# A change to a kernel

A Trainium2 kernel in raw Bass. Each change is traced through the code before it is run; then its result is given, and at the end why.

## The inputs

From the reference program:

~~~python
kernel_name = 'mk_seq_preln_d2_jaxref_r8_07df1a'
~~~

The reference program's inputs, by name, type and shape:

~~~text
L0_attn_x: float32 [4, 1024, 256]
L0_attn_W_Q: float32 [256, 256]
L0_attn_W_K: float32 [256, 256]
L0_attn_W_V: float32 [256, 256]
L0_attn_W_O: float32 [256, 256]
L0_ffn_gate_w: float32 [32, 256]
L0_ffn_gate_bias: float32 [32]
L0_ffn_fc1_w: float32 [128, 256]
L0_ffn_fc2_w: float32 [256, 128]
L0_ffn_w1: float32 [32, 128, 128]
L0_ffn_w2: float32 [32, 128, 128]
L0_ffn_shared_up_w: float32 [512, 256]
L0_ffn_shared_down_w: float32 [256, 512]
L1_attn_slope_rate: float32 [16, 1, 1]
L1_attn_w_qkv: float32 [256, 6144]
L1_attn_w_gate: float32 [256, 2048]
L1_attn_w_out: float32 [2048, 256]
L1_attn_rms_weight: float32 [2048]
L1_ffn_gate_weight: float32 [128, 256]
L1_ffn_gate_up_proj: float32 [48, 192, 256]
L1_ffn_down_proj: float32 [48, 256, 96]
L1_ffn_old_to_new: int32 [128]
~~~

## The kernel

This version passes the check below. Parts that the changes do not touch are left out, as marked.

~~~python
import itertools
from contextlib import ExitStack
import concourse.bass as bass
from concourse import mybir
F32 = mybir.dt.float32
F32R = mybir.dt.float32r
BF16 = mybir.dt.bfloat16
U32 = mybir.dt.uint32
I32 = mybir.dt.int32
ALU = mybir.AluOpType
ACT = mybir.ActivationFunctionType
AX = mybir.AxisListType
P = 128
D = 256
KD = D // P
BATCH, SEQ = 4, 1024
T = BATCH * SEQ
TILES = T // P
CHUNK = 512
CHUNKS = T // CHUNK
TPC = CHUNK // P
NEG = -1.0e30
CREDIT = 4
def done(step):
    return step + 1 + CREDIT
class Phase:
# ... lines 27 to 35 left out
    def sb(self, name, shape, dt=F32):
        return self.ctx.enter_context(self.nc.sbuf_tensor(f"{self.name}_{name}", shape, dt))
    def ps(self, name, shape, dt=F32):
        return self.ctx.enter_context(self.nc.psum_tensor(f"{self.name}_{name}", shape, dt))
    def sem(self, name):
        self.owned.append(self.nc.alloc_semaphore(f"{self.name}_{name}"))
        return self.owned[-1]
    def sems(self, names):
        return [self.sem(n) for n in names.split()]
    def block(self):
        return self.ctx.enter_context(self.nc.Block())
def give_credit(eng, *sems):
    for s in sems:
        eng.sem_inc(s, CREDIT)
# ... lines 50 to 52 left out
def transpose_phase(nc, name, SRC, XH, XL, ident, norm, normed=None, prefetch=(), x_in=(),
                    stored_before=()):
    with Phase(nc, name) as ph:
# ... lines 56 to 60 left out
        rows = ph.sb("rows", [P, 2, TPC, D])
        tr = ph.ps("tr", [P, 2, KD, CHUNK])
# ... lines 63 to 69 left out
        def _(dve):
# ... lines 71 to 90 left out
            def make_low(g):
                dve.wait_ge(high_ready, g + 1)
                cols = slice(g * CHUNK, (g + 1) * CHUNK)
                nc.vector.tensor_tensor(XL[:, :, cols], tr[:, g % 2], XH[:, :, cols].bitcast(F32),
                                        ALU.subtract).then_inc(low_ready, 1)
# ... lines 96 to 151 left out
        def _(sp):
            for to, source in prefetch:
                sp.dma_start(to, source).then_inc(fetched, 16)
            if normed is not None:
                sp.sem_inc(stored0, 16)
                sp.sem_inc(stored1, 16)
                with sp.Fori(0, CHUNKS // 2) as i:
                    for u in range(2):
                        g = i * 2 + u
                        sp.wait_ge(rows_ready, done(g))
                        sp.dma_start(normed[bass.ds(g * CHUNK, CHUNK), 0:D].rearrange("(t p) n -> p t n", p=P),
                                     rows[:, u]).then_inc((stored0, stored1)[u], 16)
# ... lines 164 to 166 left out
                sp.wait_ge(fetched, 16 * len(prefetch))
            for sem in stored_before:
                sp.wait_ge(sem, 16)
# ... lines 170 to 182 stand in the diff
    loads = []
# ... lines 184 to 190 stand in the diff
def attention_inputs_phase(nc, a, x, X, raw, q_parts, k_parts, v_rows, QR, KR, V, ident, identb, mask_q):
    R, G8 = 2 * KD, CHUNKS
    with Phase(nc, "inp") as ph:
# ... lines 194 to 198 left out
        rstd = ph.sb("rstd", [P, TILES])
        shift = ph.sb("shift", [P, TILES])
# ... lines 201 to 218 stand in the diff
        XN = TILES // len(x_in)
        HALVES = [(w, m) for w in range(2) for m in range(KD)]
# ... lines 221 to 223 left out
        def cols_of(g):
            return slice(g * TPC, (g + 1) * TPC)
        @block.sync
        def _(sp):
            first_unit = unit_loads(0, q_parts, k_parts, v_rows, QR, KR, V)
            src = x.rearrange("(t p) n -> p t n", p=P)
            for g, part_in in enumerate(x_in):
                sp.dma_start(X[:, XN * g:XN * (g + 1), :], src[:, XN * g:XN * (g + 1), :]).then_inc(part_in, 16)
                if g == 0:
                    for n, w in enumerate(("Q", "K", "V")):
                        sp.dma_start(raw[:, :, n, :], a[f"L0_attn_W_{w}"].rearrange("(k p) n -> p k n", p=P))\
                            .then_inc(w_in, 16)
            for g in range(CHUNKS):
                for r, (w, m) in enumerate(HALVES):
                    t = g * TPC + r
                    sp.wait_ge(v_copied, t + 1)
                    sp.dma_start(v_rows[:, t * P:(t + 1) * P, :].rearrange("g p n -> p g n"),
# ... lines 241 to 252 stand in the diff
            for r in range(R):
                sp.wait_ge(stored[r], 16 * CHUNKS)
                sp.wait_ge(v_stored[r], 16 * CHUNKS)
            sp.wait_ge(unit_in, 16 * NLOAD)
        @block.gpsimd
        def _(pool):
            nc.gpsimd.memset(ident[:], 0.0).then_inc(pool_set, 1)
            nc.gpsimd.memset(mask_q[:], 0.0).then_inc(pool_set, 1)
            nc.gpsimd.memset(vt[:], 0.0).then_inc(pool_set, 1)
            pool.wait_ge(pool_set, 3)
            nc.gpsimd.affine_select(out=ident[:], in_=ident[:], compare_op=ALU.not_equal, fill=1.0, base=0,
                                    pattern=[[-1, P]], channel_multiplier=1).then_inc(ident_ready, 1)
            nc.gpsimd.memset(vt[:, :, :, AD:AD + 1], 1.0).then_inc(v_set, 1)
            nc.gpsimd.affine_select(out=mask_q[:], in_=mask_q[:], compare_op=ALU.is_ge, fill=NEG, base=0,
# ... lines 267 to 280 stand in the diff
            def roots(g):
                act.wait_ge(var_ready, g + 1)
# ... lines 283 to 291 left out
            def make_high(g):
                if g >= 2:
                    act.wait_ge(projected, (g - 1) * R)
                    act.wait_ge(v_proj, (g - 1) * TPC)
                act.wait_ge(transposed, g + 1)
                nc.scalar.activation(XH[:, g % 2], TR[:], ACT.Copy).then_inc(high_ready, 1)
            def top_part(g, r):
                n = g * R + r
                if g:
# ... lines 301 to 310 stand in the diff
                if g:
                    act.wait_ge(v_stored[j], 16 * g)
                nc.scalar.activation(vt[:, j, :, 0:AD], PV[:, j % 2, 0:D].rearrange("p (h d) -> p h d", d=AD), ACT.Copy)\
                    .then_inc(v_copied, 1)
# ... lines 315 to 318 left out
            nc.scalar.activation(WH[:], raw[:], ACT.Copy).then_inc(wh_ready, 1)
# ... lines 320 to 322 left out
            for g in range(CHUNKS):
# ... lines 324 to 326 left out
                    make_high(g + 1)
                top_part(g, 0)
# ... lines 329 to 342 stand in the diff
                if g % (XN // TPC) == 0:
                    dve.wait_ge(x_in[g // (XN // TPC)], 16)
                for t in tiles_of(g):
                    nc.vector.bn_stats(stats[:, t, :], X[:, t, :]).then_inc(stats_ready, 1)
# ... lines 347 to 358 left out
            def make_low(g):
                dve.wait_ge(high_ready, g + 1)
                nc.vector.tensor_tensor(XL[:, g % 2], TR[:], XH[:, g % 2].bitcast(F32), ALU.subtract)\
                    .then_inc(low_ready, 1)
# ... lines 363 to 373 stand in the diff
            scales(1)
            dve.wait_ge(wh_ready, 1)
            nc.vector.tensor_tensor(WL[:], raw[:], WH[:].bitcast(F32), ALU.subtract).then_inc(wl_ready, 1)
# ... lines 377 to 388 left out
        def _(pe):
            def turn_over(g):
# ... lines 391 to 393 left out
                for k in range(KD):
                    for j in range(TPC):
                        ins = nc.tensor.transpose(TR[:, k, j * P:(j + 1) * P], rows[:, g % 2, j, k * P:(k + 1) * P],
                                                  ident[:])
                ins.then_inc(transposed, 1)
# ... lines 399 to 407 stand in the diff
                        ins = nc.tensor.matmul(PQ[:, r], W[:, k, w, m * P:(m + 1) * P], xs[:, g % 2, k],
                                               start=(s == 0), stop=(s == 3 * KD - 1))
                        s += 1
                ins.then_inc(projected, 1)
            def project_values(g, j):
                t = g * TPC + j
                if t >= 2:
                    pe.wait_ge(v_copied, t - 1)
# ... lines 416 to 421 left out
                ins.then_inc(v_proj, 1)
# ... lines 423 to 432 left out
def score_phase(nc, q_parts, k_parts, v_rows, max_rows, QR, KR, V, AO, ident, identb, mask_q, slope, decays, kdec,
                bdec):
    QT = SEQ // P
    SCALE = 1.0 / float(AD) ** 0.5
    PIECES = []
# ... lines 438 to 447 stand in the diff
    def layout(half, group):
        at, out = 0, []
        for kt in group:
            q0, n = span(half, kt)
            out.append((kt, q0, n, at))
            at += n
        return out, at
    STEPS = [(half, g) for half in range(2) for g in range(len(GROUPS[half]))]
    NSTEPS = len(STEPS)
    NS = NSTEPS * HG
    NP = len(PIECES)
    HALF0 = len(GROUPS[0])
    LAST_OF = (HALF0 - 1, NSTEPS - 1)
    def diagonals(s):
        half, g = STEPS[s]
# ... lines 463 to 480 stand in the diff
        pos_i = ph.sb("pos_i", [P, 3, LBLK], I32)
        pos = ph.sb("pos", [P, 3, LBLK])
# ... lines 483 to 505 stand in the diff
        block = ph.block()
        def landed(n):
            return 16 * NLOAD * (n // SLOTS + (n % SLOTS > 0))
        @block.sync
        def _(sp):
            sp.sem_inc(m_out, 16)
            def load(n):
                for to, source in unit_loads(n, q_parts, k_parts, v_rows, QR, KR, V):
# ... lines 514 to 523 stand in the diff
            maxima(0)
            for n in range(UNITS):
                if n + 3 < UNITS:
                    sp.wait_ge(pe_pv, done(n * NSTEPS - 1))
                    load(n + 3)
                if n + 1 < UNITS:
                    maxima(n + 1)
                if n == 0:
                    sp.wait_ge(tab_ready, LH)
                    sp.dma_start(decays.rearrange("h p w l -> p h w l"), tab[:]).then_inc(tab_stored, 16)
# ... lines 534 to 547 stand in the diff
            pool.wait_ge(iota_ready, 3)
            nc.gpsimd.tensor_scalar(pos[:], pos_i[:], 0.0, None, ALU.max).then_inc(pos_ready, 1)
            pool.wait_ge(slope_in, 16)
            nc.gpsimd.tensor_scalar(nslopes[:], slopes[:], -1.0, None, ALU.mult).then_inc(pos_ready, 1)
            for h in range(LH):
# ... lines 553 to 559 stand in the diff
                top = pm[:, w, :, :, 0].rearrange("p h t -> p t h")
                minus = minus_one[:].rearrange("p (o l) -> p o l", o=1).to_broadcast([P, QT, HG])
                nc.gpsimd.tensor_tensor(mx[:], top, minus, ALU.mult).then_inc(mx_done, 1)
                pool.wait_ge(m_tr, done(n - 1))
# ... lines 564 to 574 stand in the diff
                for at in diagonals(s):
                    part = PR[:, (n * NSTEPS + s) % BUFS, :, at:at + P]
                    nc.gpsimd.affine_select(out=part, in_=part, compare_op=ALU.is_ge, fill=0.0, base=0,
                                            pattern=[[0, HG], [1, P]], channel_multiplier=-1).then_inc(pool_cut, 1)
            max_parts(0)
            cut_future(0, 0)
            for n in range(UNITS):
# ... lines 582 to 588 stand in the diff
                            cut_future(n + 1, 0)
        @block.tensor
        def _(pe):
            give_credit(pe, pe_m, m_tr, pe_s, pe_pv, pe_ot)
            def max_piece(count):
                n, p = divmod(count, NP)
# ... lines 595 to 633 stand in the diff
                if g == 0:
                    pe.wait_ge(act_o, done(2 * n + half - 1))
                pe.wait_ge(act_p, done(n * NS + (s + 1) * HG - 1))
                if CUTS[s]:
                    pe.wait_ge(pool_cut, done(n * NCUTS + sum(CUTS[:s + 1]) - 1))
                items, _ = layout(half, GROUPS[half][g])
                last = s == LAST_OF[half]
                for j, (kt, q0, nq, at) in enumerate(items):
                    for h in range(HG):
                        ins = nc.tensor.matmul(PV[VW * h:VW * (h + 1), q0:q0 + nq], V[:, u, kt, h, :],
                                               PR[:, st % BUFS, h, at:at + nq], start=(g == 0 and j == 0),
# ... lines 645 to 663 stand in the diff
                        scores(n, *part)
                    elif kind == "S" and n + 1 < UNITS:
                        scores(n + 1, 0, part[1])
                    elif kind == "V":
                        values(n, *part)
                    elif kind == "M":
                        max_piece((n + 1) * NP + SHIFT + part[0])
                    elif kind == "R" and n + 1 < UNITS:
                        max_rows_out(n + 1)
                    elif kind == "O":
                        outputs(n, *part)
        @block.scalar
# ... lines 676 to 689 stand in the diff
                nc.scalar.activation(OS[:], PV[:], ACT.Copy).then_inc(act_o, 1)
# ... lines 691 to 697 stand in the diff
                    .then_inc(tab_exp, 1)
# ... lines 699 to 706 stand in the diff
                        exps(n, *part)
                    elif kind == "S" and n + 1 < UNITS:
                        exps(n + 1, 0, part[1])
                    elif kind == "V" and part[0] in LAST_OF:
                        copy_out(n, LAST_OF.index(part[0]))
                    elif kind == "R" and n + 1 < UNITS:
                        max_row(n + 1)
        @block.vector
        def _(dve):
            give_credit(dve, dve_m, pm_done, dve_rc, dve_o)
            def max_piece(count):
# ... lines 718 to 730 stand in the diff
                w = n % 2
                dve.wait_ge(dve_m, done((n + 1) * NP - 1))
# ... lines 733 to 739 stand in the diff
                b, hg = n // (AH // HG), n % (AH // HG)
                dst = AO[:, b * QT + half * TPC:b * QT + (half + 1) * TPC, hg * HG * AD:(hg + 1) * HG * AD]
                nc.vector.tensor_tensor(dst.rearrange("p t (h d) -> p t h d", d=AD), tr[:, :, :, 0:AD],
                                        rc[:].to_broadcast([P, TPC, HG, AD]), ALU.mult).then_inc(dve_o, 1)
            for count in range(NP + SHIFT):
                max_piece(count)
            for n in range(UNITS):
                for kind, part in TURN:
                    if kind == "M":
                        max_piece((n + 1) * NP + SHIFT + part[0])
# ... lines 750 to 764 stand in the diff
        AO = held.enter_context(nc.sbuf_tensor("AO", [P, TILES, D], F32, side="right"))
        score_phase(nc, q_parts, k_parts, v_rows, max_rows, QR, KR, V, AO, ident, identb, mask_q,
# ... lines 767 to 773 left out
def front_phase(nc, a, AO, X, LH, LL, first_w, roots, ident, out, odd, rows):
    E, G, N = EXPERTS, GROUPS_E, PER_GROUP
    TAKEN = -3.0e38
    STEPS = CHUNKS + 2
    BT = 2 * TPC
    BG = BT * G
    with Phase(nc, "front") as ph:
# ... lines 781 to 805 left out
        scores = ph.sb("scores", [P, 2, BT, E])
# ... lines 807 to 821 left out
        top = ph.sb("top", [P, BT, 8])
# ... lines 823 to 828 left out
        TR = ph.ps("TR", [P, KD, CHUNK])
# ... lines 830 to 832 left out
        (wo_in, wu_in, wg_in, down_in, bias_in, first_in, zeroed, cleared, woh_ready, wol_ready, wh_ready, wl_ready,
         gh_ready, gl_ready) = ph.sems(
            "wo_in wu_in wg_in down_in bias_in first_in zeroed cleared woh_ready wol_ready wh_ready wl_ready "
            "gh_ready gl_ready")
        (pe_a, act_ah, dve_al, pe_p, dve_p, stats_ready, mv_ready, var_ready, std_ready, rstd_ready, scale_ready,
         lines_ready, pe_n, act_xh, dve_xl, pe_l, act_lh, dve_ll, pe_h, act_r, act_su, pe_s, dve_s) = ph.sems(
            "pe_a act_ah dve_al pe_p dve_p stats_ready mv_ready var_ready std_ready rstd_ready scale_ready "
            "lines_ready pe_n act_xh dve_xl pe_l act_lh dve_ll pe_h act_r act_su pe_s dve_s")
        (pe_g, act_sig, pe_sc, act_sc, chain, positive, rooted, roots_ready, pe_ro, act_ro, stored0, stored1) = ph.sems(
            "pe_g act_sig pe_sc act_sc chain positive rooted roots_ready pe_ro act_ro stored0 stored1")
        stored = (stored0, stored1)
# ... lines 844 to 849 left out
        def _(sp):
# ... lines 851 to 860 left out
            sp.dma_start(out[T:T + SPARE, :], zero[:, 0:D]).then_inc(cleared, 16)
            sp.dma_start(rows[T:T + SPARE, :], zero[:]).then_inc(cleared, 16)
            blank = zero[:, 0:D].rearrange("p (o n) -> p o n", o=1)
            sp.dma_start(odd[0:BLANKS * SPARE, :].rearrange("(t p) n -> p t n", p=SPARE),
                         blank.to_broadcast([SPARE, BLANKS, D])).then_inc(cleared, 16)
# ... lines 866 to 1095 left out
        def _(dve):
# ... lines 1097 to 1109 left out
            def low(g):
# ... lines 1111 to 1241 left out
def experts_phase(nc, X, LH, LL, roots, views, wraw, fc2, W1H, W1L, W2H, W2L):
    E = EXPERTS
    AHEAD = 4
    QE = 4
    NQ = E // QE
    BUFS = 4
    COPY_AT, OUT_AFTER, ADD_AT = 2, (4, 7), (7, 10)
    with Phase(nc, "experts") as ph:
# ... lines 1250 to 1274 left out
        def _(sp):
            def load(g, q):
                src = roots[bass.ds(g, 1), q * QE:(q + 1) * QE, :].rearrange("o e n -> o (e n)")
# ... lines 1278 to 1300 left out
        def _(dve):
# ... lines 1302 to 1316 left out
            def low(g, e):
# ... lines 1318 to 1337 left out
        def _(pool):
            give_credit(pool, pool_hl)
            def low(g, e):
# ... lines 1341 to 1348 left out
            def weight_high(w, e):
                raw, landed, count = part(w, e)
                pool.wait_ge(landed, count)
                nc.gpsimd.tensor_scalar(HIGH[w][:, e:e + HALF, :], raw, 1.0, None, ALU.mult).then_inc(pool_wh, 1)
            def weight_low(w, e):
                raw, landed, count = part(w, e)
# ... lines 1355 to 1468 left out
def latent_moe_layer(nc, a, X, AO, held, ident, out, odd, rows):
    with ExitStack() as c:
# ... lines 1471 to 1474 left out
        roots = nc.dram_tensor("B_roots", (CHUNKS, EXPERTS, CHUNK), F32, kind="Internal").ap()
# ... lines 1476 to 1483 left out
def linear_attention_phase(nc, X, XH, XL, ident, raw, wo_raw, dec_in, w_qkv, w_gate, w_out, rms_w, decays, kdec, bdec,
# ... lines 1485 to 1489 left out
    with Phase(nc, "lin") as ph:
# ... lines 1491 to 1515 left out
        S = ph.ps("S", [P, B4, P])
        KT = ph.ps("KT", [P, B4, P])
        O = ph.ps("O", [P, B4, P])
# ... lines 1519 to 1618 left out
        def _(act):
# ... lines 1620 to 1627 left out
            def queries(n, u):
# ... lines 1629 to 1790 left out
        def _(dve):
# ... lines 1792 to 1810 left out
            def add_output(i, c):
                for half in range(2):
                    dve.wait_ge(pe_out[half], done(i))
                    dve.wait_ge(dve_acc[half], done(i - 1))
                    dst = acc_v[:, 2 * half:2 * half + 2, c, :]
# ... lines 1816 to 1880 left out
def linear_attention_layer(nc, a, X, ident, decays, kdec, bdec, acc, rs, gate, o2n, x_rows, x_first):
    with ExitStack() as c:
        XH = c.enter_context(nc.sbuf_tensor("C_XH", [P, KD, T], F32R))
        XL = c.enter_context(nc.sbuf_tensor("C_XL", [P, KD, T], F32R))
        raw = c.enter_context(nc.sbuf_tensor("C_w", [P, 4, KD, 2 * P], F32))
# ... lines 1886 to 1898 left out
KEPT, OLD, WIDTH, CAP, TOP_D = 48, 128, 96, 96, 8
BLANKS = (T + 96) // 96
ROW = D + KEPT
SLOTS = 8
JOINS = 4
def ranking_phase(nc, raw, o2n, x_rows, x_first, acc, rs, ident, rows, out, idx):
    HI, LO = CAP // 8, 8
    EG = KEPT // 8
# ... lines 1907 to 1909 left out
    with Phase(nc, "rank") as ph:
# ... lines 1911 to 1940 left out
        top = ph.sb("top", [P, TILES, 8])
# ... lines 1942 to 1949 left out
        before = ph.sb("before", [P, 2, KEPT], BF16)
# ... lines 1951 to 1958 left out
        parts = ph.sb("parts", [CAP, EG, 2, LO])
# ... lines 1960 to 1963 left out
        tr = ph.ps("tr", [P, KD, CHUNK])
# ... lines 1965 to 1967 left out
        SL = ph.ps("SL", [CAP, 2, CHUNK])
# ... lines 1969 to 1978 left out
        (dve_picked, dve_parts, dve_value, dve_spread, pe_idx, dve_unused, x_ready, stored, slots_set) = ph.sems(
            "dve_picked dve_parts dve_value dve_spread pe_idx dve_unused x_ready stored slots_set")
        block = ph.block()
        STEPS = CHUNKS + 5
# ... lines 1983 to 2077 left out
        def _(pe):
# ... lines 2079 to 2090 left out
            for i in range(STEPS):
# ... lines 2092 to 2114 left out
                if g is not None:
# ... lines 2116 to 2122 left out
                    for j in range(TPC - 1):
                        here = sel[:, b, j:j + 1, :].to_broadcast([P, TPC - 1 - j, KEPT])
                        nc.tensor.matmul(POS[:, (j + 1) * KEPT:COLS], eighths[:], here, start=False, stop=False,
                                         skip_group_check=True)
# ... lines 2127 to 2139 left out
                if g is not None:
# ... lines 2141 to 2143 left out
                    for t in range(TPC):
                        for m in range(EG):
                            at = t * KEPT + m * 8
# ... lines 2147 to 2155 left out
        def _(act):
# ... lines 2157 to 2177 left out
            for i in range(STEPS):
# ... lines 2179 to 2196 left out
                if g is not None:
# ... lines 2198 to 2203 left out
                    for j in range(TPC):
                        part = slice(j * KEPT, (j + 1) * KEPT)
                        ins = nc.scalar.activation(BB[:, g % 3, LO:2 * LO, part], B[:, g % 2, :, part], ACT.Copy,
                                                   scale=float((g * TPC + j) * P))
# ... lines 2208 to 2220 left out
        def _(dve):
# ... lines 2222 to 2339 left out
            for half, (m0, m1) in enumerate(((0, 4), (4, EG))):
                n = m1 - m0
                src = SL[:, half, 0:n * P].rearrange("p (x e) -> p x e", e=8)
# ... lines 2343 to 2359 left out
def kept_experts_phase(nc, a, rows, out, odd, idx, ident):
    gu = a["L1_ffn_gate_up_proj"]
    dn = a["L1_ffn_down_proj"]
    S = SLOTS
    with Phase(nc, "kept") as ph:
# ... lines 2365 to 2393 left out
        def _(pool):
# ... lines 2395 to 2419 left out
            parts = T // JOINS
# ... lines 2421 to 2500 left out
def build_program(nc, a, out):
    x = a["L0_attn_x"].rearrange("b s d -> (b s) d")
    with ExitStack() as ctx:
        def keep(name, shape, dt=F32):
            return ctx.enter_context(nc.sbuf_tensor(name, shape, dt))
        X = keep("X", [P, TILES, D])
        x_at = nc.sbuf_base - TILES * D * 4
        ident = keep("ident", [P, P])
# ... lines 2509 to 2511 left out
        rows = nc.dram_tensor("token_rows", (T + SPARE, ROW), F32, kind="Internal").ap()
        odd = nc.dram_tensor("odd_sums", (T + SPARE, D), F32, kind="Internal").ap()
        held = ExitStack()
        AO = attention_layer(nc, a, x, X, held, ident, decays, kdec, bdec)
# ... lines 2516 to 2527 left out
SPARE = 96
# ... lines 2529 to 2547 left out
~~~

## The check

Each version is built for the chip and then run in the instruction-level simulator with its race detector on. The run must end, and the outputs must be finite and agree with the reference within bounds. A version can fail by a data race, a semaphore race, a deadlock, NaN or inf, wrong values, a read of memory that it has not written, or a refusal by the build. The simulator fills memory that was never written with NaN and refuses most reads of bytes that still belong to an earlier tile.

## Change 1, to the kernel above

~~~diff
--- before.py
+++ after.py
@@ -170,13 +170,15 @@
 AH, AD = 16, 16
 HG = 4
 UNITS = BATCH * AH // HG
-TERMS = 3
-QK_TERMS = ((0, 0), (0, 1), (1, 0), (1, 1), (0, 2), (2, 0))
+PAIRS = HG // 2
+TERMS = 2
+QK_TERMS = ((0, 0), (0, 1), (1, 0))
 ROWS_QK = len(QK_TERMS) * AD
 ROWS_ALL = ROWS_QK + TERMS
+LANE = P // 2
 VW = 32
 UNIT_SLOTS = 4
-NLOAD = 2 * len(QK_TERMS) + 1
+NLOAD = 2 * 2 * len(QK_TERMS) + 1
 UNIT_AT = SEQ // CHUNK + 1
 def unit_loads(n, q_parts, k_parts, v_rows, QR, KR, V):
     b, hg, u = n // (AH // HG), n % (AH // HG), n % UNIT_SLOTS
@@ -184,7 +186,10 @@
     for j, (tq, tk) in enumerate(QK_TERMS):
         for parts, t, dst in ((q_parts, tq, QR), (k_parts, tk, KR)):
             src = parts[t, hg * HG * AD:(hg + 1) * HG * AD, b * SEQ:(b + 1) * SEQ]
-            loads.append((dst[j * AD:(j + 1) * AD, u], src.rearrange("(h d) n -> d h n", d=AD)))
+            by_lane = src.rearrange("(r c d) n -> c d r n", c=2, d=AD)
+            for c in range(2):
+                at = c * LANE + j * AD
+                loads.append((dst[at:at + AD, u].bitcast(F32), by_lane[c]))
     loads.append((V[:, u].rearrange("p t h d -> p t (h d)"),
                   v_rows[hg, b * SEQ:(b + 1) * SEQ, :].rearrange("(t p) n -> p t n", p=P)))
     return loads
@@ -201,18 +206,17 @@
         rows = ph.sb("rows", [P, 2, TPC, D])
         XH = ph.sb("XH", [P, 2, KD, CHUNK], F32R)
         XL = ph.sb("XL", [P, 2, KD, CHUNK], F32R)
-        parts = ph.sb("parts", [P, R, TERMS, CHUNK], BF16)
-        rest = ph.sb("rest", [P, R, CHUNK])
+        parts = ph.sb("parts", [P, R, TERMS, CHUNK], F32R)
         vt = ph.sb("vt", [P, TPC, AH, VW])
         TR = ph.ps("TR", [P, KD, CHUNK])
         PQ = ph.ps("PQ", [P, R, CHUNK])
         PV = ph.ps("PV", [P, 2, CHUNK])
         (w_in, unit_in, pool_set, ident_ready, pool_sel, identb_ready, v_set, stats_ready, mv_ready, var_ready,
          std_ready, rstd_ready, scale_ready, rows_ready, transposed, high_ready, low_ready, wh_ready, wl_ready,
-         projected, top, rest_ready, mid_dve, mid_act, low, v_proj, v_copied) = ph.sems(
+         projected, top, low, v_proj, v_copied, lane_rows) = ph.sems(
             "w_in unit_in pool_set ident_ready pool_sel identb_ready v_set stats_ready mv_ready var_ready "
             "std_ready rstd_ready scale_ready rows_ready transposed high_ready low_ready wh_ready wl_ready "
-            "projected top rest_ready mid_dve mid_act low v_proj v_copied")
+            "projected top low v_proj v_copied lane_rows")
         x_in = [ph.sem(f"x_in{g}") for g in range(4)]
         stored = [ph.sem(f"stored{r}") for r in range(R)]
         v_stored = [ph.sem(f"v_stored{j}") for j in range(TPC)]
@@ -241,12 +245,13 @@
                                  vt[:, r].rearrange("p (g h) d -> p g (h d)", g=AH // HG)).then_inc(v_stored[r], 16)
                     sp.wait_ge(low, g * R + r + 1)
                     sp.dma_start((q_parts, k_parts)[w][:, m * P:(m + 1) * P, g * CHUNK:(g + 1) * CHUNK]
-                                 .rearrange("t p n -> p t n"), parts[:, r]).then_inc(stored[r], 16)
+                                 .rearrange("t p n -> p t n"), parts[:, r].bitcast(F32)).then_inc(stored[r], 16)
                     k = (g - UNIT_AT) * R + r
                     if 0 <= k < NLOAD:
                         to, source = first_unit[k]
                         sp.dma_start(to, source).then_inc(unit_in, 16)
                 if g == UNIT_AT - 1:
+                    sp.wait_ge(lane_rows, 2)
                     for r in range(R):
                         sp.wait_ge(stored[r], 16 * SEQ // CHUNK)
                         sp.wait_ge(v_stored[r], 16 * SEQ // CHUNK)
@@ -267,14 +272,8 @@
                                     pattern=[[-1, P]], channel_multiplier=1).then_inc(pool_sel, 1)
             pool.wait_ge(ident_ready, 1)
             nc.gpsimd.tensor_scalar(identb[:], ident[:], 1.0, None, ALU.mult).then_inc(identb_ready, 1)
-            for n in range(CHUNKS * R):
-                r = n % R
-                pool.wait_ge(rest_ready, n + 1)
-                if r % 2:
-                    pool.wait_ge(mid_act, n // 2 + 1)
-                else:
-                    pool.wait_ge(mid_dve, n // 2 + 1)
-                nc.gpsimd.tensor_tensor(parts[:, r, 2], rest[:, r], parts[:, r, 1], ALU.subtract).then_inc(low, 1)
+            for c in range(2):
+                nc.gpsimd.memset(KR[c * LANE + 32:(c + 1) * LANE].bitcast(F32), 1.0).then_inc(lane_rows, 1)
         @block.scalar
         def _(act):
             act.preload_act_table(ACT.Sqrt)
@@ -301,10 +300,6 @@
                     act.wait_ge(stored[r], 16 * g)
                 act.wait_ge(projected, n + 1)
                 nc.scalar.activation(parts[:, r, 0], PQ[:, r], ACT.Copy).then_inc(top, 1)
-            def middle_part(g, r):
-                n = g * R + r
-                act.wait_ge(rest_ready, n + 1)
-                nc.scalar.activation(parts[:, r, 1], rest[:, r], ACT.Copy).then_inc(mid_act, 1)
             def copy_values(g, j):
                 t = g * TPC + j
                 act.wait_ge(v_proj, t + 1)
@@ -329,14 +324,12 @@
                 copy_values(g, 0)
                 top_part(g, 1)
                 copy_values(g, 1)
-                middle_part(g, 1)
                 top_part(g, 2)
                 copy_values(g, 2)
                 if g + 2 < CHUNKS:
                     make_rows(g + 2)
                 top_part(g, 3)
                 copy_values(g, 3)
-                middle_part(g, 3)
         @block.vector
         def _(dve):
             def variances(g):
@@ -363,11 +356,10 @@
             def remainder(g, r):
                 n = g * R + r
                 if g:
-                    dve.wait_ge(low, n - R + 1)
+                    dve.wait_ge(stored[r], 16 * g)
                 dve.wait_ge(top, n + 1)
-                nc.vector.tensor_tensor(rest[:, r], PQ[:, r], parts[:, r, 0], ALU.subtract).then_inc(rest_ready, 1)
-                if r % 2 == 0:
-                    nc.vector.tensor_tensor(parts[:, r, 1], PQ[:, r], parts[:, r, 0], ALU.subtract).then_inc(mid_dve, 1)
+                nc.vector.tensor_tensor(parts[:, r, 1], PQ[:, r], parts[:, r, 0].bitcast(F32), ALU.subtract)\
+                    .then_inc(low, 1)
             variances(0)
             scales(0)
             variances(1)
@@ -399,9 +391,7 @@
             def project(g, r):
                 w, m = HALVES[r]
                 if g:
-                    pe.wait_ge(rest_ready, (g - 1) * R + r + 1)
-                    if r % 2 == 0:
-                        pe.wait_ge(mid_dve, ((g - 1) * R + r) // 2 + 1)
+                    pe.wait_ge(low, (g - 1) * R + r + 1)
                 s = 0
                 for W, xs in ((WH, XH), (WH, XL), (WL, XH)):
                     for k in range(KD):
@@ -438,10 +428,10 @@
     for t in range(QT):
         for k0 in range(0, (t + 1) * P, CHUNK):
             nk = min(CHUNK, (t + 1) * P - k0)
-            nh = {1: 4, 2: 2}.get(nk // P, 1)
-            PIECES += [(t, k0, nk, h0, nh) for h0 in range(0, HG, nh)]
+            np = PAIRS if nk * PAIRS <= CHUNK else 1
+            PIECES += [(t, k0, nk, p0, np) for p0 in range(0, PAIRS, np)]
     GROUPS = ([[0], [1, 3], [2]], [[4], [5, 7], [6], [0], [1], [2], [3]])
-    BUFS, RING = 4, 3
+    BUFS, RING, BANKS = 4, 3, 2
     def span(half, kt):
         q0 = max(0, kt * P - half * CHUNK)
         return q0, CHUNK - q0
@@ -463,18 +453,30 @@
         return [at for kt, q0, nq, at in layout(half, GROUPS[half][g])[0] if half * CHUNK + q0 == kt * P]
     CUTS = [len(diagonals(s)) for s in range(NSTEPS)]
     NCUTS = sum(CUTS)
-    SHIFT = 20
+    SHIFT = 12
     SLOTS = UNIT_SLOTS
-    ORDER = ("S1.0 S1.1 M M S1.2 S1.3 S2.0 M M S2.1 V0 S2.2 M S2.3 S3.0 M S3.1 S3.2 M M S3.3 M S4.0 M "
-             "S4.1 V1 V2 M S4.2 S4.3 M S5.0 M M V3 S5.1 M S5.2 S5.3 M S6.0 M S6.1 M S6.2 M S6.3 V4 M M "
-             "M S7.0 S7.1 M S7.2 V5 R M S7.3 M M S8.0 M S8.1 M V6 M S8.2 M S8.3 M O0 S9.0 M S9.1 V7 V8 "
-             "M S9.2 M S9.3 M S10.0 M S10.1 V9 M S10.2 M S10.3 O1")
+    ORDER = ("S1.0 M S1.1 V0 S2.0 M S2.1 M S3.0 M M S3.1 V1 S4.0 M V2 M S4.1 M S5.0 M S5.1 V3 S6.0 M M S6.1 V4 "
+             "R M S7.0 M V5 S7.1 M S8.0 M V6 S8.1 M V7 S9.0 M M S9.1 V8 S10.0 O0 M V9 S10.1 M O1")
     TURN = []
     for word in ORDER.split():
         kind, part = word[0], [int(x) for x in word[1:].split(".") if x]
         if kind == "M":
             part = [sum(k == "M" for k, _ in TURN)]
         TURN.append((kind, part))
+    max_uses = [("M", c) for c in range(NP + SHIFT)]
+    exp_uses = [("R", 0)] + [("S", 2 * p + c) for p in range(PAIRS) for c in range(2)]
+    for n in range(UNITS):
+        for kind, part in TURN:
+            if kind == "M" and (n + 1) * NP + SHIFT + part[0] < UNITS * NP:
+                max_uses.append(("M", (n + 1) * NP + SHIFT + part[0]))
+            elif kind == "O":
+                max_uses.append(("O", 2 * n + part[0]))
+            elif kind == "S" and n * NSTEPS + part[0] < UNITS * NSTEPS:
+                exp_uses += [("S", n * NS + part[0] * HG + 2 * part[1] + c) for c in range(2)]
+            elif kind == "R" and n + 1 < UNITS:
+                exp_uses.append(("R", n + 1))
+    max_slot = {use: k for k, use in enumerate(max_uses)}
+    exp_slot = {use: k for k, use in enumerate(exp_uses)}
     with Phase(nc, "score") as ph:
         slopes = ph.sb("slopes", [P, LH])
         nslopes = ph.sb("nslopes", [P, LH])
@@ -483,23 +485,20 @@
         tab = ph.sb("tab", [P, LH, 2, LBLK])
         pm = ph.sb("pm", [P, 2, HG, QT, 2])
         mx = ph.sb("mx", [P, QT, HG])
-        mrest = ph.sb("mrest", [P, QT, HG])
-        mparts = ph.sb("mparts", [P, QT, TERMS, HG], BF16)
-        mrow = ph.sb("mrow", [TERMS * HG, SEQ], BF16)
+        mparts = ph.sb("mparts", [P, QT, TERMS, HG], F32R)
+        mrow = ph.sb("mrow", [QT * TERMS * HG, P], F32R)
         PR = ph.sb("PR", [P, BUFS, HG, CHUNK])
         OS = ph.sb("OS", [P, CHUNK])
         rc = ph.sb("rc", [P, TPC, HG, 1])
         minus_one = ph.sb("minus_one", [P, HG])
-        SM = ph.ps("SM", [P, RING, CHUNK])
+        SM = ph.ps("SM", [P, BANKS, 2, CHUNK])
         SE = ph.ps("SE", [P, RING, CHUNK])
         PV = ph.ps("PV", [P, CHUNK])
-        TR = ph.ps("TR", [P, CHUNK])
-        TRB = TR[:].bitcast(BF16)
         loaded = [ph.sem(f"loaded{u}") for u in range(SLOTS)]
         m_in = [ph.sem(f"m_in{u}") for u in range(SLOTS)]
-        (ones_set, rows_set, pe_m, dve_m, pm_done, mx_done, mh, mr1, mm, ml, m_tr, m_row, m_out,
+        (ones_set, pe_m, dve_m, pm_done, mx_done, mh, ml, m_tr, m_row, m_out,
          pe_s, act_p, pool_cut, pe_pv, act_o, pe_ot, dve_rc, dve_o) = ph.sems(
-            "ones_set rows_set pe_m dve_m pm_done mx_done mh mr1 mm ml m_tr m_row m_out "
+            "ones_set pe_m dve_m pm_done mx_done mh ml m_tr m_row m_out "
             "pe_s act_p pool_cut pe_pv act_o pe_ot dve_rc dve_o")
         (slope_in, iota_ready, pos_ready, tab_exp, tab_ready, tab_stored) = ph.sems(
             "slope_in iota_ready pos_ready tab_exp tab_ready tab_stored")
@@ -514,10 +513,13 @@
                     sp.dma_start(to, source).then_inc(loaded[n % SLOTS], 16)
             def maxima(n):
                 sp.wait_ge(m_row, done(n))
-                sp.dma_start(max_rows, mrow[:]).then_inc(m_out, 16)
+                sp.dma_start(max_rows, mrow[:].bitcast(F32)).then_inc(m_out, 16)
                 sp.wait_ge(m_out, (n + 2) * 16)
-                sp.dma_start(QR[ROWS_QK:ROWS_ALL, n % SLOTS], max_rows.rearrange("(t h) n -> t h n", t=TERMS))\
-                    .then_inc(m_in[n % SLOTS], 16)
+                by_lane = max_rows.rearrange("(t a r c) n -> c a r t n", t=QT, a=TERMS, r=PAIRS)
+                for c in range(2):
+                    for r in range(PAIRS):
+                        sp.dma_start(QR[c * LANE + ROWS_QK:c * LANE + ROWS_ALL, n % SLOTS, r]
+                                     .bitcast(F32).rearrange("a (t n) -> a t n", t=QT), by_lane[c, :, r]).then_inc(m_in[n % SLOTS], 16)
             sp.dma_start(slopes[:], slope.rearrange("(o h) -> o h", o=1).to_broadcast([P, LH])).then_inc(slope_in, 16)
             for n in range(1, 3):
                 load(n)
@@ -534,14 +536,11 @@
             sp.wait_ge(tab_stored, 16)
             for u in range(SLOTS):
                 sp.wait_ge(loaded[u], landed(UNITS - SLOTS + u))
-                sp.wait_ge(m_in[u], 16 * (UNITS // SLOTS))
+                sp.wait_ge(m_in[u], 32 * PAIRS * (UNITS // SLOTS))
         @block.gpsimd
         def _(pool):
             nc.gpsimd.memset(minus_one[:], -1.0).then_inc(ones_set, 1)
             pool.wait_ge(ones_set, 1)
-            for u in range(SLOTS):
-                nc.gpsimd.memset(KR[ROWS_QK:P, u], 1.0).then_inc(rows_set, 1)
-                pool.wait_ge(rows_set, u + 1)
             nc.gpsimd.iota(pos_i[:, 0, :], [[1, LBLK]], base=1, channel_multiplier=0).then_inc(iota_ready, 1)
             nc.gpsimd.iota(pos_i[:, 1, :], [[1, LBLK]], base=0, channel_multiplier=-1).then_inc(iota_ready, 1)
             nc.gpsimd.iota(pos_i[:, 2, :], [[0, LBLK]], base=LBLK - 1, channel_multiplier=-1).then_inc(iota_ready, 1)
@@ -553,7 +552,7 @@
                 pool.wait_ge(tab_exp, h + 1)
                 nc.gpsimd.affine_select(out=tab[:, h, 1, :], in_=tab[:, h, 1, :], compare_op=ALU.is_ge, fill=0.0,
                                         base=0, pattern=[[1, LBLK]], channel_multiplier=-1).then_inc(tab_ready, 1)
-            give_credit(pool, mx_done, mh, mr1, mm, ml, pool_cut)
+            give_credit(pool, mx_done, mh, ml, pool_cut)
             def max_parts(n):
                 w = n % 2
                 pool.wait_ge(pm_done, done(n))
@@ -564,11 +563,7 @@
                 nc.gpsimd.tensor_tensor(mparts[:, :, 0, :], top, minus, ALU.mult).then_inc(mh, 1)
                 pool.wait_ge(mx_done, done(n))
                 pool.wait_ge(mh, done(n))
-                nc.gpsimd.tensor_tensor(mrest[:], mx[:], mparts[:, :, 0, :], ALU.subtract).then_inc(mr1, 1)
-                nc.gpsimd.tensor_tensor(mparts[:, :, 1, :], mx[:], mparts[:, :, 0, :], ALU.subtract).then_inc(mm, 1)
-                pool.wait_ge(mr1, done(n))
-                pool.wait_ge(mm, done(n))
-                nc.gpsimd.tensor_tensor(mparts[:, :, 2, :], mrest[:], mparts[:, :, 1, :], ALU.subtract)\
+                nc.gpsimd.tensor_tensor(mparts[:, :, 1, :], mx[:], mparts[:, :, 0, :].bitcast(F32), ALU.subtract)\
                     .then_inc(ml, 1)
             def cut_future(n, s):
                 pool.wait_ge(act_p, done(n * NS + (s + 1) * HG - 1))
@@ -582,7 +577,7 @@
                 for kind, part in TURN:
                     if kind == "M" and part[0] == NP - SHIFT and n + 1 < UNITS:
                         max_parts(n + 1)
-                    if kind == "S" and part[1] == HG - 1 and CUTS[part[0] % NSTEPS]:
+                    if kind == "S" and part[1] == PAIRS - 1 and CUTS[part[0] % NSTEPS]:
                         if part[0] < NSTEPS:
                             cut_future(n, part[0])
                         elif n + 1 < UNITS:
@@ -595,39 +590,59 @@
                 if n >= UNITS:
                     return
                 u = n % SLOTS
-                t, k0, nk, h0, nh = PIECES[p]
+                t, k0, nk, p0, np = PIECES[p]
                 if p == 0 and n:
                     pe.wait_ge(loaded[u], landed(n))
-                pe.wait_ge(dve_m, done(count - RING))
-                for j in range(nh):
-                    at = j * nk
-                    edge = k0 + nk == (t + 1) * P
-                    ins = nc.tensor.matmul(SM[:, count % RING, at:at + nk], QR[0:ROWS_QK, u, h0 + j, t * P:(t + 1) * P],
-                                           KR[0:ROWS_QK, u, h0 + j, k0:k0 + nk], start=True, stop=not edge)
-                    if edge:
-                        ins = nc.tensor.matmul(SM[:, count % RING, at + nk - P:at + nk], identb[:], mask_q[:],
-                                               start=False, stop=True)
+                k = max_free(("M", count))
+                queries = slice(t * P, (t + 1) * P)
+                edge = k0 + nk == (t + 1) * P
+                for j in range(np):
+                    for c in range(2):
+                        rows = slice(c * LANE, c * LANE + ROWS_QK)
+                        ins = nc.tensor.matmul(SM[:, k % BANKS, c, j * nk:(j + 1) * nk], QR[rows, u, p0 + j, queries],
+                                               KR[rows, u, p0 + j, k0:k0 + nk], start=(j == 0), stop=not edge,
+                                               skip_group_check=True)
+                if edge:
+                    for turn in range(2):
+                        for c in range(2):
+                            lane = slice(c * LANE, (c + 1) * LANE)
+                            into = SM[:, k % BANKS, c ^ turn, 0:np * nk].rearrange("p (j k) -> p j k", j=np)
+                            future = mask_q[lane].rearrange("p (o k) -> p o k", o=1).to_broadcast([LANE, np, P])
+                            ins = nc.tensor.matmul(into[:, :, nk - P:nk], identb[lane], future, start=False,
+                                                   stop=turn == 1, skip_group_check=True)
                 ins.then_inc(pe_m, 1)
+            def max_free(use):
+                k = max_slot[use]
+                if k >= BANKS:
+                    kind, before = max_uses[k - BANKS]
+                    pe.wait_ge(dve_o if kind == "O" else dve_m, done(before))
+                return k
+            def exp_free(use):
+                k = exp_slot[use]
+                if k >= RING:
+                    kind, before = exp_uses[k - RING]
+                    pe.wait_ge(m_row if kind == "R" else act_p, done(before))
+                return k
             def max_rows_out(n):
                 pe.wait_ge(ml, done(n))
-                pe.wait_ge(dve_o, done(2 * n - 3))
-                for t in range(QT):
-                    ins = nc.tensor.transpose(TRB[0:TERMS * HG, t * P:(t + 1) * P],
-                                              mparts[:, t].rearrange("p a h -> p (a h)"), identb[:])
-                ins.then_inc(m_tr, 1)
-            def scores(n, s, h):
+                k = exp_free(("R", n))
+                nc.tensor.transpose(SE[0:QT * TERMS * HG, k % RING, 0:P],
+                                    mparts[:].bitcast(F32).rearrange("p t a h -> p (t a h)"), ident[:]).then_inc(m_tr, 1)
+            def scores(n, s, r):
                 half, g = STEPS[s]
-                u, e = n % SLOTS, n * NS + s * HG + h
-                if s == 0 and h == 0:
-                    pe.wait_ge(m_in[u], (n // SLOTS + 1) * 16)
-                    pe.wait_ge(rows_set, min(n + 1, SLOTS))
-                pe.wait_ge(act_p, done(e - RING))
+                u, e = n % SLOTS, n * NS + s * HG + 2 * r
+                if s == 0 and r == 0:
+                    pe.wait_ge(m_in[u], (n // SLOTS + 1) * 32 * PAIRS)
+                banks = [exp_free(("S", e + c)) % RING for c in range(2)]
                 items, _ = layout(half, GROUPS[half][g])
                 for kt, q0, nq, at in items:
                     q = half * CHUNK + q0
-                    ins = nc.tensor.matmul(SE[:, e % RING, at:at + nq], KR[0:ROWS_ALL, u, h, kt * P:(kt + 1) * P],
-                                           QR[0:ROWS_ALL, u, h, q:q + nq], start=True, stop=True)
-                ins.then_inc(pe_s, 1)
+                    for c, bank in enumerate(banks):
+                        rows = slice(c * LANE, c * LANE + ROWS_ALL)
+                        ins = nc.tensor.matmul(SE[:, bank, at:at + nq], KR[rows, u, r, kt * P:(kt + 1) * P],
+                                               QR[rows, u, r, q:q + nq], start=True, stop=True)
+                        if kt == items[-1][0]:
+                            ins.then_inc(pe_s, 1)
             def values(n, s):
                 half, g = STEPS[s]
                 u, st = n % SLOTS, n * NSTEPS + s
@@ -645,19 +660,17 @@
                                                stop=(last and j == len(items) - 1), skip_group_check=True)
                 ins.then_inc(pe_pv, 1)
             def outputs(n, half):
+                k = max_free(("O", 2 * n + half))
                 pe.wait_ge(act_o, done(2 * n + half))
-                pe.wait_ge(dve_o, done(2 * n + half - 1))
-                if n + 1 < UNITS or half == 0:
-                    pe.wait_ge(m_row, done(min(n + 1, UNITS - 1)))
                 for t in range(TPC):
-                    ins = nc.tensor.transpose(TR[:, t * P:(t + 1) * P], OS[:, t * P:(t + 1) * P], ident[:])
+                    ins = nc.tensor.transpose(SM[:, k % BANKS, 0, t * P:(t + 1) * P], OS[:, t * P:(t + 1) * P], ident[:])
                 ins.then_inc(pe_ot, 1)
             for count in range(NP + SHIFT):
                 max_piece(count)
                 if count == NP + SHIFT // 3:
                     max_rows_out(0)
-            for h in range(HG):
-                scores(0, 0, h)
+            for r in range(PAIRS):
+                scores(0, 0, r)
             for n in range(UNITS):
                 for kind, part in TURN:
                     if kind == "S" and part[0] < NSTEPS:
@@ -676,14 +689,16 @@
         def _(act):
             act.preload_act_table(ACT.Exp)
             give_credit(act, act_p, act_o, m_row)
-            def exps(n, s, h):
+            def exps(n, s, r):
                 half, g = STEPS[s]
-                e, st = n * NS + s * HG + h, n * NSTEPS + s
+                st = n * NSTEPS + s
                 items, width = layout(half, GROUPS[half][g])
                 act.wait_ge(pe_pv, done(st - BUFS))
-                act.wait_ge(pe_s, done(e))
-                nc.scalar.activation(PR[:, st % BUFS, h, 0:width], SE[:, e % RING, 0:width], ACT.Exp, scale=SCALE)\
-                    .then_inc(act_p, 1)
+                for h in (2 * r, 2 * r + 1):
+                    e = n * NS + s * HG + h
+                    act.wait_ge(pe_s, done(e))
+                    nc.scalar.activation(PR[:, st % BUFS, h, 0:width], SE[:, exp_slot["S", e] % RING, 0:width], ACT.Exp,
+                                         scale=SCALE).then_inc(act_p, 1)
             def copy_out(n, half):
                 act.wait_ge(pe_ot, done(2 * n + half - 1))
                 act.wait_ge(pe_pv, done(n * NSTEPS + LAST_OF[half]))
@@ -691,7 +706,8 @@
             def max_row(n):
                 act.wait_ge(m_tr, done(n))
                 act.wait_ge(m_out, (n + 1) * 16)
-                nc.scalar.activation(mrow[:], TRB[0:TERMS * HG, :], ACT.Copy).then_inc(m_row, 1)
+                nc.scalar.activation(mrow[:], SE[0:QT * TERMS * HG, exp_slot["R", n] % RING, 0:P], ACT.Copy)\
+                    .then_inc(m_row, 1)
             act.wait_ge(pos_ready, 2)
             for h in range(LH):
                 nc.scalar.activation(tab[:, h, :, :], pos[:, 0:2, :], ACT.Exp, scale=nslopes[:, h:h + 1])\
@@ -699,8 +715,8 @@
             nc.scalar.activation(kdec[:], nslopes[:], ACT.Exp, scale=pos[:, 2, 0:1])
             nc.scalar.activation(bdec[:], nslopes[:], ACT.Exp, scale=float(LBLK))
             max_row(0)
-            for h in range(HG):
-                exps(0, 0, h)
+            for r in range(PAIRS):
+                exps(0, 0, r)
             for n in range(UNITS):
                 for kind, part in TURN:
                     if kind == "S" and part[0] < NSTEPS:
@@ -718,13 +734,14 @@
                 n, p = divmod(count, NP)
                 if n >= UNITS:
                     return
-                t, k0, nk, h0, nh = PIECES[p]
+                t, k0, nk, p0, np = PIECES[p]
+                k = max_slot["M", count]
                 if p == 0 and n >= 2:
                     dve.wait_ge(ml, done(n - 2))
                 dve.wait_ge(pe_m, done(count))
-                nc.vector.tensor_reduce(pm[:, n % 2, h0:h0 + nh, t, k0 // CHUNK],
-                                        SM[:, count % RING, 0:nh * nk].rearrange("p (h k) -> p h k", h=nh), AX.X,
-                                        ALU.max).then_inc(dve_m, 1)
+                heads = pm[:, n % 2, 2 * p0:2 * (p0 + np), t, k0 // CHUNK].rearrange("p (r c) -> p c r", c=2)
+                nc.vector.tensor_reduce(heads, SM[:, k % BANKS, :, 0:np * nk].rearrange("p c (r k) -> p c r k", r=np),
+                                        AX.X, ALU.max).then_inc(dve_m, 1)
                 if p == NP - 1:
                     join_pieces(n)
             def join_pieces(n):
@@ -733,7 +750,7 @@
                 nc.vector.tensor_tensor(pm[:, w, :, QT // 2:QT, 0], pm[:, w, :, QT // 2:QT, 0],
                                         pm[:, w, :, QT // 2:QT, 1], ALU.max).then_inc(pm_done, 1)
             def normalise(n, half):
-                tr = TR[:].rearrange("p (t h d) -> p t h d", t=TPC, h=HG)
+                tr = SM[:, max_slot["O", 2 * n + half] % BANKS, 0].rearrange("p (t h d) -> p t h d", t=TPC, h=HG)
                 dve.wait_ge(pe_ot, done(2 * n + half))
                 nc.vector.reciprocal(rc[:], tr[:, :, :, AD:AD + 1]).then_inc(dve_rc, 1)
                 dve.wait_ge(dve_rc, done(2 * n + half))
@@ -750,15 +767,15 @@
                     elif kind == "O":
                         normalise(n, *part)
 def attention_layer(nc, a, x, X, held, ident, decays, kdec, bdec):
-    q_parts = nc.dram_tensor("q_parts", (TERMS, D, T), BF16, kind="Internal").ap()
-    k_parts = nc.dram_tensor("k_parts", (TERMS, D, T), BF16, kind="Internal").ap()
+    q_parts = nc.dram_tensor("q_parts", (TERMS, D, T), F32, kind="Internal").ap()
+    k_parts = nc.dram_tensor("k_parts", (TERMS, D, T), F32, kind="Internal").ap()
     v_rows = nc.dram_tensor("v_rows", (AH // HG, T, HG * VW), F32, kind="Internal").ap()
-    max_rows = nc.dram_tensor("max_rows", (TERMS * HG, SEQ), BF16, kind="Internal").ap()
+    max_rows = nc.dram_tensor("max_rows", (SEQ // P * TERMS * HG, P), F32, kind="Internal").ap()
     with ExitStack() as c:
         mask_q = c.enter_context(nc.sbuf_tensor("mask_q", [P, P], BF16))
         identb = c.enter_context(nc.sbuf_tensor("identb", [P, P], BF16))
-        QR = c.enter_context(nc.sbuf_tensor("A_QR", [P, UNIT_SLOTS, HG, SEQ], BF16))
-        KR = c.enter_context(nc.sbuf_tensor("A_KR", [P, UNIT_SLOTS, HG, SEQ], BF16))
+        QR = c.enter_context(nc.sbuf_tensor("A_QR", [P, UNIT_SLOTS, PAIRS, SEQ], F32R))
+        KR = c.enter_context(nc.sbuf_tensor("A_KR", [P, UNIT_SLOTS, PAIRS, SEQ], F32R))
         V = c.enter_context(nc.sbuf_tensor("A_V", [P, UNIT_SLOTS, SEQ // P, HG, VW], F32))
         with nc.sbuf_tensor("A_w_qkv", [P, KD, 3, D], F32) as raw:
             attention_inputs_phase(nc, a, x, X, raw, q_parts, k_parts, v_rows, QR, KR, V, ident, identb, mask_q)
~~~

### Trace

1. The hunks, in order.
- Constants: `TERMS=2`, `ROWS_QK=48`, `ROWS_ALL=50`, `LANE=64`, `PAIRS=2`, `NLOAD=13`.
- `unit_loads`: two lanes, partitions `c*64+j*16`, destination `.bitcast(F32)`.
- Inputs phase: `parts` becomes F32R; `rest`, `mid_*` and the Pool subtract go; DVE increments `low`; Pool memsets `KR` lanes on `lane_rows`; SP waits on it.
- `PIECES`, `SHIFT=12`, `ORDER`, tables `max_slot` and `exp_slot`.
- PSUM: `SM [P,2,2,512]`, `SE`, `PV`; `TR` removed; SBUF: `mrow [64,128]`.
- `maxima`: four DMAs on `m_in`; `rows_set`, `mr1`, `mm` removed.
- PE: `max_piece`, `scores` on two row lanes; transposes move to `SE` and `SM`; `outputs` loses its `dve_o` and `m_row` waits.
- ACT and DVE readers follow; DRAM tensors become F32; `QR`, `KR` become F32R.

2. Space. PSUM: `SM` 4 banks + `SE` 3 + `PV` 1 = 8 of 8. `QR` is 4·2·1024·4 = 32 KiB, equal to 4·4·1024·2. `parts` takes 16 KiB against 12 + 8 before. Both memories fit.

3. Inputs phase. The memsets cover partitions 32–63 and 96–127; loads with j=2 overwrite 32–47 and 96–111. Is that write-after-write ordered? `sp.wait_ge(lane_rows, 2)` stands at g=2 (`UNIT_AT=3`), and the first load has k=0 at g=3. k runs to 19, so all 13 loads issue, and `unit_in` reaches 208. Rows 48–49 and 112–113 keep 1.0, and no load touches them. `remainder` rewrites `parts[:, r, 1]` after `stored[r] >= 16*g`. `project` waits on `low`, which follows `top`, so both readers of `PQ[:, r]` are done.

4. Counts. Pieces for t=0..7: 1, 1, 2, 2, 3, 3, 4, 4, so NP=20. `ORDER` holds 20 `M`. Unit n+1's last piece is M index 7 of turn n; Pool's `max_parts(n+1)` is at index `NP-SHIFT`=8, and `R` follows index 10. `m_in` gains 4·16 = 64 = `32*PAIRS` per unit. `pe_s` gains two per `scores`, matching the two activations of one `exps`.

5. Cycles? S4..S10 need V0..V6 through `pe_pv done(st-4)`; each V is earlier in `ORDER`. V8 follows S8.1 and V9 follows S9.1. `copy_out(n,1)` at V9 needs `pe_ot done(2n)`, and O0 precedes V9. S10.0 needs `m_in` of unit n+1, which `R` feeds. In the prologue `exp_uses` gives R0 slot 0, S0 slot 1, S1 slot 2, and S2 reuses bank 0 after `m_row done(0)`. No wait points forward.

6. `max_rows`, `mx`. `maxima(n+1)` overwrites `max_rows` after `m_row done(n+1)`, behind `m_tr` from PE, and PE has already passed the `m_in` wait of `scores(n,0,0)`, so the four reads have landed. With `mr1` and `mm` gone, the last reader of `mx` is the `ml` subtract. PE waits `ml done(n)` in `max_rows_out(n)` before unit n+1's last piece, which leads to `pm_done(n+1)`; for n=0 that is count 24 before count 39. The chain holds.

7. Accumulation in `max_piece`. For p=0, np=2, nk=128: j=0 starts banks c=0 and c=1; j=1 has `start=False` on columns 128–255, whose bits were cleared, so it overwrites. The mask then adds. The two halves `identb[lane]`, `mask_q[lane]` sum to the whole mask. The values agree.

8. Row tiles in that mask loop. The Trainium skill, "TensorE: Matmul & The Clock Gate", states that the row tile position follows the operands' start partition and that matmuls in different row groups run concurrently. Here c=0 is rows 0–63 and c=1 rows 64–127. `identb[lane]` has 128 columns, so every matmul writes all four quadrants. With `into = SM[:, k % BANKS, c ^ turn, ...]` the sequence is:
- turn 0, c=0: rows 0, bank 0
- turn 0, c=1: rows 64, bank 1
- turn 1, c=0: rows 0, bank 1
- turn 1, c=1: rows 64, bank 0

The second and third write the same columns of bank 1 from different row tiles, back to back. Is anything between them? No wait is emitted in the loop; the only semaphore is `ins.then_inc(pe_m, 1)` after it. The Trainium skill, "PSUM — Partial Sum Buffer", states that different row tiles may not access one bank at once, that software must synchronise them, and that such writes raise the collision error. `edge` is true at count 0 (t=0, `0+128 == 128`), so the conflict is in the first piece and in every edge piece after it.

9. `scores`. c=0 and c=1 go to distinct `SE` banks, and every reuse of a bank passes `exp_free`, which waits for ACT's read of the earlier use. Row tiles are separated here.

10. The removed `pe.wait_ge(dve_o, done(2*n+half-1))` also ordered `rc`: `reciprocal(rc[:], ...)` against the previous multiply, which reads `rc`. In a middle turn the uses are O0, M, M, O1; the second M reuses O0's slot and waits `dve_o`, ahead of O1. In turn 14, `300+12+p < 320` keeps only p<8, so the list ends M319, O28, O29, O30, O31. O29 waits on `dve_m done(319)`, not on `dve_o done(28)`; O30 waits on O28 only. `act_o done(29)` leads back to `pe_ot` and `pe_pv`, never to `dve_o`. On DVE the reciprocal of O29 directly follows the multiply of O28 with only `pe_ot` awaited. That is a same-engine write-after-read on `rc` with no semaphore, also at O30 and O31; whether queue order covers it the Trainium skill does not say.

11. Operand legality. The transpose of `mparts` as F32 `[128,64]` gives 64 partitions, F32 into PSUM. DMAs are F32 to F32, so SP performs no cast. `QR` and `KR` are read as F32R yet written through F32 views by DMA and memset; whether the build accepts that, or float32r in 64-row tiles, the Trainium skill does not say. The point stays open and cannot be settled from the printed lines.

12. Weighing. Space, counts, first writes and wait cycles close. The conflict of step 8 is present on every schedule and is met at the first `max_piece`; the `rc` hazard of step 10 comes late, in units 14 and 15, and is of the same class. A refusal over step 11 would come earlier but rests on nothing printed. The forecast is a data race, the unsynchronised row-tile writes into one `SM` bank.

Verdict before the run: it fails with a data race (chance of passing: 20 in 100).

### Result

The version failed with a data race.

~~~text
RaceCondition: Serialization hazard (Pool instruction with Q7 core 2 writing SBUF partitions 32-47 then Pool instruction with Q7 core 0 writing SBUF partitions 32-47): the earlier instruction is Pool instruction #12 and engine Pool is only synchronized with Pool instructions through #9 when the current instruction issues; two Q7 cores both reading, or both writing, the same 16 SBUF partitions at the same time can corrupt data and hang the Pool engine (seen on trn2 hardware). Make the Pool engine wait for the earlier instruction's completion before it issues the current one.
Earlier instruction:
I-232 :  PL TensorScalarPtr wait:S[inp_ident_ready]>=1 out=[dt.bfloat16@identb_set:[[128, 128], [1, 128]]] in=[dt.float32@ident_set:[[128, 128], [1, 128]], 1] op0=AluOpType.mult reverse0=False op1=AluOpType.bypass reverse1=False apply_transpose=False is_tensor_scalar_addr=False is_scalar_tensor_tensor=False is_tensor_tensor_scan=False negate_second_output=False  update:S[inp_identb_ready]++1
Current instruction:
I-233 :  PL Memset out=[dt.float32@A_KR_set+262144:[[8192, 32], [1, 8192]]] mode=Const constant=1065353216  update:S[inp_lane_rows]++1
~~~

## Trying a fix

No step found this. The earlier instruction, Pool #12, is the `identb` `tensor_scalar` over 128 partitions: its core 2 writes partitions 32-47. The current one is the change's first `KR` memset, for c=0, on partitions 32-63. Q7 cores count from the operand's start partition, so its core 0 writes 32-47. `ident_ready` covers Pool only through #9, and no wait covers #12. The c=1 memset, at 96, meets cores 6 and 7 likewise. A repair must make Pool wait for `identb_ready` before the loop; that covers both memsets, whose own partitions are disjoint. The same slip may follow: the score phase's `minus_one` memset starts at partition 0. A likely barrier at the block's end covers it, but a Pool wait on `lane_rows` makes it certain.

~~~diff
--- before.py
+++ after.py
@@ -273,6 +273,8 @@
             pool.wait_ge(ident_ready, 1)
             nc.gpsimd.tensor_scalar(identb[:], ident[:], 1.0, None, ALU.mult).then_inc(identb_ready, 1)
+            pool.wait_ge(identb_ready, 1)
             for c in range(2):
                 nc.gpsimd.memset(KR[c * LANE + 32:(c + 1) * LANE].bitcast(F32), 1.0).then_inc(lane_rows, 1)
+            pool.wait_ge(lane_rows, 2)
         @block.scalar
         def _(act):
~~~

With `identb_ready` at 1, every core has finished #12 and what stood before it in its queue, so neither memset shares partitions with a running core. Both waits count increments that Pool itself issues earlier, so no cycle and no new space arise. The remaining risk is a fault that the first one hid: the row tiles of step 8 in one `SM` bank, or `rc` in step 10. That keeps the chance moderate. Chance of passing: 55 in 100.

The patched version failed with a data race.

~~~text
PsumBankConflict: PSUM bank conflict (core 0): PE WRITE(score_SM) and the earlier PE WRITE(score_SM) both use PSUM bank 1, partitions 0-31, and nothing orders them: the earlier instruction is PE instruction #454 and engine PE is only synchronized with PE instructions through #448. PSUM collision: two Tensor Engine matmuls from different row tiles (stationary operands at SBUF partitions 64 and 0, tiling mode 64x128) write the same PSUM bank quadrant (partitions 0-127 and 0-127) without ordering. The PE array runs different row tiles of one tiling mode concurrently; on trn2 this is NRT error 1004 (PSUM_COLLISION) at 4 or more fp32 columns per matmul and silently wrong sums at 1-2 columns. Order the two with a semaphore wait, or put them on different banks. (neuron-cc's scheduler fences such pairs, in a pass concourse does not run; Tile serializes the accesses to each PSUM bank.)
[cut]
~~~

### A second try, on top of the first

The first fault is gone: the Pool message no longer appears, and a fault that it hid now shows. Step 8 found it. The earlier PE #454 starts at SBUF partition 64 and the current instruction at 0; both write `score_SM` bank 1. Only #448 is synchronized, so #449 to #452 fit piece 0's four products, #453 and #454 turn 0, and the next one turn 1 with c=0, where `c ^ turn` is 1. The message's end is cut. A full 128-row mask product per bank supplies both lanes' sum without a second 64-row tile there, and needs no PE wait in every edge piece. Step 10's `rc` likewise trusts queue order: O29 to O31 await no `dve_o` before `reciprocal`, so that wait returns on DVE.

~~~diff
--- before.py
+++ after.py
@@ -606,11 +606,9 @@
                                                skip_group_check=True)
                 if edge:
-                    for turn in range(2):
-                        for c in range(2):
-                            lane = slice(c * LANE, (c + 1) * LANE)
-                            into = SM[:, k % BANKS, c ^ turn, 0:np * nk].rearrange("p (j k) -> p j k", j=np)
-                            future = mask_q[lane].rearrange("p (o k) -> p o k", o=1).to_broadcast([LANE, np, P])
-                            ins = nc.tensor.matmul(into[:, :, nk - P:nk], identb[lane], future, start=False,
-                                                   stop=turn == 1, skip_group_check=True)
+                    future = mask_q[:].rearrange("p (o k) -> p o k", o=1).to_broadcast([P, np, P])
+                    for c in range(2):
+                        into = SM[:, k % BANKS, c, 0:np * nk].rearrange("p (j k) -> p j k", j=np)
+                        ins = nc.tensor.matmul(into[:, :, nk - P:nk], identb[:], future, start=False,
+                                               stop=True, skip_group_check=True)
                 ins.then_inc(pe_m, 1)
             def max_free(use):
@@ -755,4 +753,5 @@
                 tr = SM[:, max_slot["O", 2 * n + half] % BANKS, 0].rearrange("p (t h d) -> p t h d", t=TPC, h=HG)
                 dve.wait_ge(pe_ot, done(2 * n + half))
+                dve.wait_ge(dve_o, done(2 * n + half - 1))
                 nc.vector.reciprocal(rc[:], tr[:, :, :, AD:AD + 1]).then_inc(dve_rc, 1)
                 dve.wait_ge(dve_rc, done(2 * n + half))
~~~

Each bank now takes 64-row products from one lane only, then a product of the whole array, a different tiling mode from the pair the message names. The full `identb` and `mask_q` give the same sum, and `pe_m` still counts one per piece. The `rc` wait counts an earlier DVE instruction, with credit for the first use, so it cannot deadlock. Whether the checker accepts the 64-row to 128-row change, and later phases of the run, stay the risk. Chance of passing: 77 in 100.

The patched version passed the check.

The last run confirms that the Pool and row-tile reports are gone and the outputs agree; it was not run on a chip. The patch cures both, giving up the two-lane split of the mask product. The `rc` wait was not tested alone. "O29 to O31 await no `dve_o`" is false: through PE, O30 follows done(28) and O31 done(29); each lacks its immediate predecessor's.

## Why change 1 failed

The Trainium skill, "GPSIMD Engine Reference", states that consecutive Pool instructions are no barrier between cores. In the earlier kernel full-partition subtracts followed `identb`, and waits on `ones_set` and `rows_set` stood around the offset memset. The second rule is that queue order does not keep different row tiles of one tiling mode apart in a bank; the old products all started at partition 0. On trn2 the hazards can corrupt data, hang Pool or raise the collision error.

The trace in hindsight. The forecast was right, but the first report had another cause. Step 3 ordered the memsets against the loads and never looked at their Pool neighbour. Steps 8 and 12 named a real fault that this report hid: the run after the first try stopped at it.

Step 10 is false in "never to `dve_o`": PE's piece 313 waits on `dve_o` done(27) ahead of O28; what O29 lacks is done(28), as O30 lacks done(29) and O31 done(30). The counts NP=20 and 64 in step 4 and 208 in step 3 hold.

No run reported the `rc` hazard of step 10; the patched version has neither the `c ^ turn` loop nor the unguarded `rc` write. Step 11's doubt is settled for the build, which accepted the F32 views and the 64-row tiles.

To carry over. When a change adds or moves a Pool instruction, compare the start partitions of its operands with those of the earlier Pool instructions that may still run. Where two different cores would both read or both write the same 16 partitions, even in different tensors, or one would read what the other wrote, Pool has to wait until the earlier instruction is complete. Where such an instruction moves, check the completion waits that it needs against its new neighbours. When a change splits a matmul into row tiles, check that no two matmuls from different row tiles of one tiling mode write the same quadrant of one PSUM bank without a wait or an explicit drain between them.
